# Layer 1 expert rows: tokens split into fp16 high and low parts before the DRAM store, and gathered rows turned by fp16 matmuls

A Trainium2 kernel in raw Bass, reviewed for correctness before it was run.

## The reference

~~~python
import numpy as np
import jax
import jax.numpy as jnp
def _softmax(x, axis=-1):
    return jax.nn.softmax(x, axis=axis)
def _gelu(x):
    return jax.nn.gelu(x, approximate=True)
def _silu(x):
    return jax.nn.silu(x)
def _sigmoid(x):
    return jax.nn.sigmoid(x)
def _layernorm(x, axis=-1, eps=1e-05):
    m = jnp.mean(x, axis=axis, keepdims=True)
    v = jnp.var(x, axis=axis, keepdims=True)
    return (x - m) / jnp.sqrt(v + eps)
def _scatter_add(tgt, idx, src, axis=0):
    return tgt.at[idx].add(src)
def _segment_sum(src, seg, n):
    return jax.ops.segment_sum(src, seg, n)
kernel_name = 'mk_xattn_ffn_d2_seqx_r4_99bfd0'
def setup_inputs(seed: int=0):
    np.random.seed(seed)
    _w = jnp.asarray
    def _rec_inputs():
        import jax
        import jax.numpy as jnp
        _rk = jax.random.key(seed)
        x = -0.0003929 + 0.9999 * jax.random.normal(jax.random.fold_in(_rk, 1), (8, 256, 256), jnp.float32)
        _lenS = 256 - jax.random.randint(jax.random.fold_in(_rk, 7), (8,), 0, max(1, 256 // 4) + 1, jnp.int32)
        _lenS2 = 256 - jax.random.randint(jax.random.fold_in(_rk, 8), (8,), 0, max(1, 256 // 4) + 1, jnp.int32)
        _ctx_1024P = jax.random.normal(jax.random.fold_in(_rk, 11), (8, 16, 256), jnp.float32)
        _ctx_1024c = jax.random.dirichlet(jax.random.fold_in(_rk, 511), 0.3 * jnp.ones((16,), jnp.float32), (8, 256))
        _ctx_1024t = jnp.einsum('bsk,bkd->bsd', _ctx_1024c, _ctx_1024P)
        _ctx_1024t = _ctx_1024t * jax.lax.rsqrt(jnp.mean(jnp.square(_ctx_1024t)) + 1e-12) * 0.953939
        ctx_1024 = 2.81802e-05 + 1.00001 * (_ctx_1024t + 0.3 * jax.random.normal(jax.random.fold_in(_rk, 611), (8, 256, 256), jnp.float32))
        return (x, ctx_1024)
    x, ctx_1024 = _rec_inputs()
    def _L0_xattn_setup():
        import jax, jax.numpy as jnp
        import numpy as np
        D_MODEL = 256
        NHEAD = 16
        WINDOW = 128
        key = jax.random.key(seed)
        ks = jax.random.split(key, 7)
        B, L, D = (4, 1024, D_MODEL)
        s = 0.02
        return {'q': jax.random.normal(ks[0], (B, L, D), jnp.float32), 'k': jax.random.normal(ks[1], (B, L, D), jnp.float32), 'v': jax.random.normal(ks[2], (B, L, D), jnp.float32), 'in_proj_w': jax.random.normal(ks[3], (3 * D, D), jnp.float32) * s, 'in_proj_b': jnp.zeros((3 * D,), jnp.float32), 'out_w': jax.random.normal(ks[4], (D, D), jnp.float32) * s, 'out_b': jnp.zeros((D,), jnp.float32)}
    _L0_xattn_all = _L0_xattn_setup()
    _L0_xattn_in = {k: v for k, v in _L0_xattn_all.items() if k in ('in_proj_w', 'in_proj_b', 'out_w', 'out_b')}
    del _L0_xattn_all
    def _L0_ffn_setup():
        import jax, jax.numpy as jnp
        import numpy as np
        D_MODEL = 256
        N_EXPERTS = 16
        TOP_K = 2
        EXPERT_DIM = 256
        SHARED_DIM = 512
        B, T = (2, 256)
        key = jax.random.key(seed)
        ks = jax.random.split(key, 7)
        std = 0.02
        return {'x': jax.random.normal(ks[0], (B, T, D_MODEL), dtype=jnp.float32), 'router_w': jax.random.normal(ks[1], (N_EXPERTS, D_MODEL), dtype=jnp.float32) * std, 'gate_up_w': jax.random.normal(ks[2], (N_EXPERTS, D_MODEL, 2 * EXPERT_DIM), dtype=jnp.float32) * std, 'down_w': jax.random.normal(ks[3], (N_EXPERTS, EXPERT_DIM, D_MODEL), dtype=jnp.float32) * std, 'shared_gate_w': jax.random.normal(ks[4], (SHARED_DIM, D_MODEL), dtype=jnp.float32) * std, 'shared_up_w': jax.random.normal(ks[5], (SHARED_DIM, D_MODEL), dtype=jnp.float32) * std, 'shared_down_w': jax.random.normal(ks[6], (D_MODEL, SHARED_DIM), dtype=jnp.float32) * std}
    _L0_ffn_all = _L0_ffn_setup()
    _L0_ffn_in = {k: v for k, v in _L0_ffn_all.items() if k in ('router_w', 'gate_up_w', 'down_w', 'shared_gate_w', 'shared_up_w', 'shared_down_w')}
    del _L0_ffn_all
    def _L1_xattn_setup():
        import jax, jax.numpy as jnp
        import numpy as np
        D_MODEL = 256
        N_HEADS = 16
        HEAD_DIM = D_MODEL // N_HEADS
        key = jax.random.key(seed)
        ks = jax.random.split(key, 10)
        B, Lq, Lkv = (4, 128, 512)
        s = 1.0 / np.sqrt(D_MODEL)
        return {'q': jax.random.normal(ks[0], (B, Lq, D_MODEL), jnp.float32), 'kv': jax.random.normal(ks[1], (B, Lkv, D_MODEL), jnp.float32), 'Wq': jax.random.normal(ks[2], (D_MODEL, D_MODEL), jnp.float32) * s, 'bq': jnp.zeros((D_MODEL,), jnp.float32), 'Wk': jax.random.normal(ks[3], (D_MODEL, D_MODEL), jnp.float32) * s, 'bk': jnp.zeros((D_MODEL,), jnp.float32), 'Wv': jax.random.normal(ks[4], (D_MODEL, D_MODEL), jnp.float32) * s, 'bv': jnp.zeros((D_MODEL,), jnp.float32), 'Wo': jax.random.normal(ks[5], (D_MODEL, D_MODEL), jnp.float32) * s, 'bo': jnp.zeros((D_MODEL,), jnp.float32)}
    _L1_xattn_all = _L1_xattn_setup()
    _L1_xattn_in = {k: v for k, v in _L1_xattn_all.items() if k in ('Wq', 'bq', 'Wk', 'bk', 'Wv', 'bv', 'Wo', 'bo')}
    del _L1_xattn_all
    def _L1_ffn_setup():
        import jax, jax.numpy as jnp
        import numpy as np
        N_EMBD = 256
        NUM_EXPERTS = 8
        TOP_K = 2
        D_FF = 4 * N_EMBD
        B, S = (4, 512)
        key = jax.random.key(seed)
        ks = jax.random.split(key, 7)
        scale = lambda fan_in: 1.0 / np.sqrt(fan_in)
        x = jax.random.normal(ks[0], (B, S, N_EMBD), dtype=jnp.float32)
        W_router = jax.random.normal(ks[1], (N_EMBD, NUM_EXPERTS), dtype=jnp.float32) * scale(N_EMBD)
        b_router = jnp.zeros((NUM_EXPERTS,), dtype=jnp.float32)
        W1 = jax.random.normal(ks[2], (NUM_EXPERTS, N_EMBD, D_FF), dtype=jnp.float32) * scale(N_EMBD)
        b1 = jnp.zeros((NUM_EXPERTS, D_FF), dtype=jnp.float32)
        W2 = jax.random.normal(ks[3], (NUM_EXPERTS, D_FF, N_EMBD), dtype=jnp.float32) * scale(D_FF)
        b2 = jnpp = jnp.zeros((NUM_EXPERTS, N_EMBD), dtype=jnp.float32)
        return {'x': x, 'W_router': W_router, 'b_router': b_router, 'W1': W1, 'b1': b1, 'W2': W2, 'b2': b2}
    _L1_ffn_all = _L1_ffn_setup()
    _L1_ffn_in = {k: v for k, v in _L1_ffn_all.items() if k in ('W_router', 'b_router', 'W1', 'b1', 'W2', 'b2')}
    del _L1_ffn_all
    return {'x': x, 'ctx_1024': ctx_1024, 'L0_xattn_in_proj_w': _L0_xattn_in['in_proj_w'], 'L0_xattn_in_proj_b': _L0_xattn_in['in_proj_b'], 'L0_xattn_out_w': _L0_xattn_in['out_w'], 'L0_xattn_out_b': _L0_xattn_in['out_b'], 'L0_ffn_router_w': _L0_ffn_in['router_w'], 'L0_ffn_gate_up_w': _L0_ffn_in['gate_up_w'], 'L0_ffn_down_w': _L0_ffn_in['down_w'], 'L0_ffn_shared_gate_w': _L0_ffn_in['shared_gate_w'], 'L0_ffn_shared_up_w': _L0_ffn_in['shared_up_w'], 'L0_ffn_shared_down_w': _L0_ffn_in['shared_down_w'], 'L1_xattn_Wq': _L1_xattn_in['Wq'], 'L1_xattn_bq': _L1_xattn_in['bq'], 'L1_xattn_Wk': _L1_xattn_in['Wk'], 'L1_xattn_bk': _L1_xattn_in['bk'], 'L1_xattn_Wv': _L1_xattn_in['Wv'], 'L1_xattn_bv': _L1_xattn_in['bv'], 'L1_xattn_Wo': _L1_xattn_in['Wo'], 'L1_xattn_bo': _L1_xattn_in['bo'], 'L1_ffn_W_router': _L1_ffn_in['W_router'], 'L1_ffn_b_router': _L1_ffn_in['b_router'], 'L1_ffn_W1': _L1_ffn_in['W1'], 'L1_ffn_b1': _L1_ffn_in['b1'], 'L1_ffn_W2': _L1_ffn_in['W2'], 'L1_ffn_b2': _L1_ffn_in['b2']}
def reference(x, ctx_1024, L0_xattn_in_proj_w, L0_xattn_in_proj_b, L0_xattn_out_w, L0_xattn_out_b, L0_ffn_router_w, L0_ffn_gate_up_w, L0_ffn_down_w, L0_ffn_shared_gate_w, L0_ffn_shared_up_w, L0_ffn_shared_down_w, L1_xattn_Wq, L1_xattn_bq, L1_xattn_Wk, L1_xattn_bk, L1_xattn_Wv, L1_xattn_bv, L1_xattn_Wo, L1_xattn_bo, L1_ffn_W_router, L1_ffn_b_router, L1_ffn_W1, L1_ffn_b1, L1_ffn_W2, L1_ffn_b2):
    import jax
    import jax.numpy as jnp
    def _L0_xattn_ref(q, k, v, in_proj_w, in_proj_b, out_w, out_b):
        import jax, jax.numpy as jnp
        import numpy as np
        D_MODEL = 256
        NHEAD = 16
        WINDOW = 128
        B, L, D = q.shape
        H, W = (NHEAD, WINDOW)
        hd = D // H
        nW = L // W
        Wq, Wk, Wv = (in_proj_w[:D], in_proj_w[D:2 * D], in_proj_w[2 * D:])
        bq, bk, bv = (in_proj_b[:D], in_proj_b[D:2 * D], in_proj_b[2 * D:])
        qp = (q @ Wq.T + bq).reshape(B, nW, W, H, hd)
        kp = (k @ Wk.T + bk).reshape(B, nW, W, H, hd)
        vp = (v @ Wv.T + bv).reshape(B, nW, W, H, hd)
        scale = 1.0 / np.sqrt(hd).astype(np.float32)
        scores = jnp.einsum('bnqhd,bnkhd->bnhqk', qp, kp) * scale
        attn = jax.nn.softmax(scores, axis=-1)
        out = jnp.einsum('bnhqk,bnkhd->bnqhd', attn, vp).reshape(B, L, D)
        return out @ out_w.T + out_b
    def _L0_ffn_ref(x, router_w, gate_up_w, down_w, shared_gate_w, shared_up_w, shared_down_w):
        import jax, jax.numpy as jnp
        import numpy as np
        D_MODEL = 256
        N_EXPERTS = 16
        TOP_K = 2
        EXPERT_DIM = 256
        SHARED_DIM = 512
        B, T = (2, 256)
        Bb, Tt, C = x.shape
        N = Bb * Tt
        E = gate_up_w.shape[0]
        logits = jnp.einsum('btc,ec->bte', x, router_w)
        top_vals, top_idx = jax.lax.top_k(logits, TOP_K)
        gates = jax.nn.sigmoid(top_vals)
        xf = x.reshape(N, C)
        sel = top_idx.reshape(N, TOP_K)
        gw = gates.reshape(N, TOP_K)
        w_full = jnp.zeros((N, E), dtype=x.dtype).at[jnp.arange(N)[:, None], sel].add(gw)
        gu = jnp.einsum('nc,ech->neh', xf, gate_up_w)
        gate, up = jnp.split(gu, 2, axis=-1)
        h = jax.nn.silu(gate) * up
        out_all = jnp.einsum('neh,ehc->nec', h, down_w)
        moe = jnp.einsum('ne,nec->nc', w_full, out_all).reshape(Bb, Tt, C)
        sg = jnp.einsum('btc,sc->bts', x, shared_gate_w)
        su = jnp.einsum('btc,sc->bts', x, shared_up_w)
        shared = jnp.einsum('bts,cs->btc', jax.nn.silu(sg) * su, shared_down_w)
        return moe + shared
    def _L1_xattn_ref(q, kv, Wq, bq, Wk, bk, Wv, bv, Wo, bo):
        import jax, jax.numpy as jnp
        import numpy as np
        D_MODEL = 256
        N_HEADS = 16
        HEAD_DIM = D_MODEL // N_HEADS
        B, Lq, _ = q.shape
        Lkv = kv.shape[1]
        qh = (q @ Wq.T + bq).reshape(B, Lq, N_HEADS, HEAD_DIM)
        kh = (kv @ Wk.T + bk).reshape(B, Lkv, N_HEADS, HEAD_DIM)
        vh = (kv @ Wv.T + bv).reshape(B, Lkv, N_HEADS, HEAD_DIM)
        scale = 1.0 / np.sqrt(HEAD_DIM).astype(np.float32)
        scores = jnp.einsum('bqhd,bkhd->bhqk', qh, kh) * scale
        attn = jax.nn.softmax(scores, axis=-1)
        ctx = jnp.einsum('bhqk,bkhd->bqhd', attn, vh).reshape(B, Lq, D_MODEL)
        out = ctx @ Wo.T + bo
        return out
    def _L1_ffn_ref(x, W_router, b_router, W1, b1, W2, b2):
        import jax, jax.numpy as jnp
        import numpy as np
        N_EMBD = 256
        NUM_EXPERTS = 8
        TOP_K = 2
        D_FF = 4 * N_EMBD
        B, S = (4, 512)
        Bv, Sv, D = x.shape
        flat_x = x.reshape(-1, D)
        T = flat_x.shape[0]
        logits = flat_x @ W_router + b_router
        top_vals, top_idx = jax.lax.top_k(logits, TOP_K)
        neg_inf = jnp.full_like(logits, -jnp.inf)
        sparse_logits = neg_inf.at[jnp.arange(T)[:, None], top_idx].set(top_vals)
        router_weights = jax.nn.softmax(sparse_logits, axis=-1)
        final_output = jnp.zeros_like(flat_x)
        for e in range(NUM_EXPERTS):
            expert_mask = jnp.any(top_idx == e, axis=-1)
            h = jax.nn.relu(flat_x @ W1[e] + b1[e])
            y = h @ W2[e] + b2[e]
            w = router_weights[:, e] * expert_mask.astype(x.dtype)
            final_output = final_output + y * w[:, None]
        return final_output.reshape(Bv, Sv, D)
    x = x + _L0_xattn_ref(_layernorm(x, axis=-1), ctx_1024, ctx_1024, L0_xattn_in_proj_w, L0_xattn_in_proj_b, L0_xattn_out_w, L0_xattn_out_b)
    x = x + _L0_ffn_ref(_layernorm(x, axis=-1), L0_ffn_router_w, L0_ffn_gate_up_w, L0_ffn_down_w, L0_ffn_shared_gate_w, L0_ffn_shared_up_w, L0_ffn_shared_down_w)
    x = x + _L1_xattn_ref(_layernorm(x, axis=-1), ctx_1024, L1_xattn_Wq, L1_xattn_bq, L1_xattn_Wk, L1_xattn_bk, L1_xattn_Wv, L1_xattn_bv, L1_xattn_Wo, L1_xattn_bo)
    x = x + _L1_ffn_ref(_layernorm(x, axis=-1), L1_ffn_W_router, L1_ffn_b_router, L1_ffn_W1, L1_ffn_b1, L1_ffn_W2, L1_ffn_b2)
    return x
_drawn_inputs = setup_inputs
def setup_inputs(seed=0):
    import zlib
    import numpy as np
    out = dict(_drawn_inputs(seed))
    spreads = {'L0_xattn_in_proj_b': (0.0, 0.1),
     'L0_xattn_out_b': (0.0, 0.1),
     'L1_xattn_bq': (0.0, 0.1),
     'L1_xattn_bk': (0.0, 0.1),
     'L1_xattn_bv': (0.0, 0.1),
     'L1_xattn_bo': (0.0, 0.1),
     'L1_ffn_b_router': (0.0, 0.1),
     'L1_ffn_b1': (0.0, 0.1),
     'L1_ffn_b2': (0.0, 0.1)}
    factors = {}
    for name, (base, spread) in spreads.items():
        noise = np.random.default_rng([zlib.crc32(name.encode()), seed]).standard_normal(out[name].shape)
        drawn = base * np.exp(spread * noise) if base else spread * noise
        out[name] = jnp.asarray(drawn.astype(out[name].dtype))
    for name, factor in factors.items():
        out[name] = (out[name] * factor).astype(out[name].dtype)
    return out
~~~

## The kernel before

This version passed the check below.

Parts that the change does not touch are left out, as marked.

~~~python
from contextlib import ExitStack
import concourse.bass as bass
from concourse import mybir
def xattn_moe_program(nc, a, out):
    F32, BF16, F16 = mybir.dt.float32, mybir.dt.bfloat16, mybir.dt.float16
    U32, I32 = mybir.dt.uint32, mybir.dt.int32
    ALU, ACT, AX = mybir.AluOpType, mybir.ActivationFunctionType, mybir.AxisListType
    ds = bass.ds
    P = 128
    N, D = a["x"].shape
    T = N // P
    KD = D // P
    TC = 4
    CW = TC * P
    NC = T // TC
    H, HD = 16, 16
    HB = P // HD
    PARTS = 2
    QK = [(0, 0), (0, 1), (1, 0)]
    KR = len(QK) * HD
    AS = 16.0
    SHIFT = 32768.0
    STACKS = 2 * len(QK)
    SCALE = float(HD) ** -0.5
    EPS = 1e-5
    V1 = HD + 1
    KV = [1, 2]
    NE = [16, 8]
    NS = [47, 39]
    QUAD = 4
    SPREAD = [[0, 1, 3, 4, 4], [0, 2, 3, 4, 5, 7, 8]]
    GROUPS = NC
    SH = 512
    SHB = SH // P
    UPW = [512, 1024]
    HK = [2, 8]
    WCOL = [KD * UPW[l] + HK[l] * D for l in range(2)]
    PIECES = 16
    PER = [PIECES // e for e in NE]
    PCOL = [WCOL[l] // PER[l] for l in range(2)]
    WS = 64.0
    HS = [64.0, 1.0]
    PASSES = [(0, 0), (1, 0), (0, 1)]
    assert all(s * P >= 2 * N + (e - 1) * (P - 1) for s, e in zip(NS, NE))
    STEPS = lambda n: [1 << i for i in range((n - 1).bit_length())]
    ctx = ExitStack()
    with ctx:
        def sb(name, shape, dt=F32):
            return ctx.enter_context(nc.sbuf_tensor(name, shape, dt))
        def sem(name):
            return ctx.enter_context(nc.semaphore(name))
        def dram(name, shape, dt):
            return nc.dram_tensor(name, shape, dt, kind="Internal").ap()
        TOKENS = 48 * P
# ... lines 55 to 68 left out
        EARLY = (NC - 1) * TC
# ... lines 70 to 74 left out
        INV_AT = [16896, 25856]
# ... lines 76 to 92 left out
        ROWS = [4, 2]
# ... lines 94 to 102 left out
        RESULTS = [4, 2]
# ... lines 104 to 113 left out
        ORDER = [[(q - FIRST0) % PIECES for q in range(PIECES)], [11, 0, 2, 1, 4, 3, 6, 5, 8, 7, 10, 9, 12, 14, 13, 15]]
# ... lines 115 to 124 left out
        NEED1 = {3: 8, 4: 10, 5: 12, 6: 13, 7: 14, 8: 15}
        up_home = sb("up_home", [P, 2, KD, D])
        sh_homes = [[att_w[:, 0], att_w[:, 1]], [up_home[:, 0], up_home[:, 1]]]
        sh_parts = [[home.bitcast(F16) for home in of] for of in sh_homes]
        SPLIT = [1, 2, 3, 4, 5, 6]
        BY_DVE = [q for q in range(PIECES) if q not in SPLIT]
        wqk = [arena4[:, 2048:3072].rearrange("p (w k d) -> p w k d", w=2, k=KD), up_home[:]]
        bqk_raw, bqk = sb("bqk_raw", [P, 2, KD]), sb("bqk", [P, 2, KD])
        far = arena4[0:16, 3072:3584].bitcast(F16)
        stats = sb("stats", [P, TC, 6])
        mean_var = sb("mean_var", [P, TC, 2])
        var_eps, std, rstd = (sb(n, [P, TC]) for n in ("var_eps", "std", "rstd"))
        neg_max = [sb(f"neg_max{u}", [P, H]) for u in range(2)]
        neg_maxT = sb("neg_maxT", [H, P], F16)
        att_raw = arena[:, 20480:20992]
        inv_den = sb("inv_den", [P, H, 1])
        logits = sb("logits", [P, T, 16])
        top = sb("top", [P, T, 8])
        top_i = sb("top_i", [P, T, 8], U32)
        idx_f = sb("idx_f", [P, 2, T, 1])
        scratch = [arena[:, 16896:19456], arena[:, 24576:25856]]
        hots = [[scratch[l][:, T * NE[l] * i:T * NE[l] * (i + 1)] for i in range(6)] for l in range(2)]
        over2 = [scratch[l][:, T * NE[l] * 6:(T * 6 + 16) * NE[l]].rearrange("p (e c) -> p e c", c=16) for l in range(2)]
        tiles_e, end0, end1, base = (sb(n, [P, 16]) for n in ("tiles_e", "end0", "end1", "base"))
        slot_f = sb("slot_f", [P, 2, T])
        slot = sb("slot", [P, 2, T], I32)
        le2 = [scratch[l][:, (T * 6 + 16) * NE[l]:(T * 6 + 16 + NS[l]) * NE[l]].rearrange("p (s e) -> p s e", e=NE[l]) for l in range(2)]
        exp_f = sb("exp_f", [P, 48])
        expert = sb("expert", [P, 48], I32)
        packed_f = sb("packed_f", [P, 48])
        packed = sb("packed", [P, 48], I32)
# ... lines 156 to 167 left out
        bank = ctx.enter_context(nc.psum_tensor("bank", [P, 8, 512], F32))
        trT = bank[:, 0:2]
        kP, vP, qP = bank[:, 2:4], bank[:, 4:6], bank[:, 6:8]
        keysP = [[kP] * NC, [kP, trT, kP, kP]]
        mx = [bank[:, 0], bank[:, 1]]
        sc = [bank[:, 2:4], bank[:, 4:6]]
        attP, misc = bank[:, 6], bank[:, 7]
        spare = bank[:, 4]
        rP = [bank[:, 6], bank[:, 7]]
        trR = bank[:, 4:6]
        posP, cntP = bank[:, 4], bank[:, 5]
        invP, gateP = cntP, posP
        sgP, suP = [bank[:, 0], bank[:, 1]], [bank[:, 2], bank[:, 3]]
        sdP = bank[:, 6:8]
        lowP = [bank[:, 0:2], bank[:, 2:4]]
        upP = [bank[:, 2 * u:2 * u + 2] for u in range(2)]
        yP = [bank[:, 4 + u, 0:D] for u in range(2)]
        rowsTP = [bank[:, 6 + u, 0:D] for u in range(2)]
        once = {n: sem(n) for n in ("consts_in", "ones_set", "far_set", "far_in", "w_in", "wqk_in", "wqk_ready", "gates_ready", "cnt_mm", "iota_ready", "bias_step", "sum_in")}
        x_in = [sem(f"x_in{c}") for c in range(min(NC, 2))]
        def block_sems(l):
            names = """var_ready sd_ready xn_ready bo_added k_mm v_mm tr_mm q_mm k_hi xT_ready q_hi
                kparts_ready qparts_ready v_ready chunk_step
                max_mm max_read nmt_mm nm_ready shift_in sc_mm exp_done pv_mm raw_ready ott_mm norm_step
                norm_done at_mm atT_ready op_mm x_att
                r_mm lg_ready xn_kept
                step routed
                w_hi w_lo xt_mm rows_hi rowsT_ready up_mm hid_a hidT_ready dn_mm y_ready x_ffn""".split()
            s = {n: sem(f"{n}_{l}") for n in names}
            s["k_in"], s["q_in"] = ([sem(f"{n}_in{u}_{l}") for u in range(2)] for n in "kq")
            s["ctx_in"] = [sem(f"ctx_in{u}_{l}") for u in range(1 if l else 2)]
            if l == 0:
                s["hid_v"] = sem("hid_v_0")
            else:
# ... lines 202 to 211 left out
        B = [block_sems(l) for l in range(2)]
# ... lines 213 to 273 left out
        W_IN, WQK_IN, CONSTS_IN = [6 * 16, 11 * 16], [16, 4 * 16], 3 * 16
# ... lines 275 to 293 left out
        COUNTED, INVERTED = [2, 4], [3, 5]
        GATED = 6
# ... lines 296 to 443 left out
        def _(pe):
# ... lines 445 to 572 left out
            def first_maxima(l, lo, hi):
                s, KW = B[l], KV[l]
                HM = H // (4 * KW)
# ... lines 576 to 596 left out
            def attend(l):
                s = B[l]
                KW = KV[l]
                NM = 4 * KW
                HM = H // NM
                NP = 2 * KW
# ... lines 603 to 750 left out
            def dispatch(l):
# ... lines 752 to 754 left out
                mm(posP[:, 0:T * E], ltri, hot[:, 0:T * E], start=True, stop=True)
                mm(cntP[:, 0:T * E], ones, hot[:, 0:T * E], start=True, stop=True).then_inc(once["cnt_mm"], 1)
            def take_high(q, half):
                s, n = B[1], 2 * SPLIT.index(q) + half
# ... lines 759 to 808 left out
            def experts(l):
                s, S = B[l], NS[l]
                UB, KW = UPW[l] // P, HK[l]
# ... lines 812 to 818 left out
                def experts_of(i, n):
                    digits = pe.value_load(packed[0:1, ds(i, 1)], min_val=0, max_val=NE[l] ** (QUAD + 2) - 1)
                    each = 4 * WCOL[l]
                    return [pe.snap((digits // NE[l] ** k) % NE[l] * each, min_val=0, max_val=(NE[l] - 1) * each) for k in range(n)]
                def place_of(second, part, lo):
                    if l == 0:
                        return 2 * (part * PCOL[0] + second * KD * UPW[0] + lo)
                    return 2 * ((second * 2 + part) * PCOL[1] + lo)
                def weights(e, second, part, lo, n):
                    return wts_bytes[:, ds(e + place_of(second, part, lo), 2 * n)].bitcast(F16)
                def find_first(e, m, k):
# ... lines 830 to 834 left out
                PER_BLOCK = len(PASSES) * KD
# ... lines 836 to 839 left out
                    if e is not None:
                        for k in range(-(-m * KW // UB), -(-(m + 1) * KW // UB)):
                            find_second(e, k)
                def first_alone(e, u):
                    for m in range(UB):
                        if m == 0:
                            find_block(e, None, 0)
                        if m + 1 < UB:
                            find_block(e, None, m + 1)
                        for n in range(m * PER_BLOCK, (m + 1) * PER_BLOCK):
                            first_product(e, u, n)
                def may_turn(i, w):
                    pe.wait_ge(rows_in[w % ROWS[l]], rows_landed(l, i, w % ROWS[l]))
                    after(pe, s["rowsT_ready"], i - 1)
                def turn_rows(i, w):
                    for k in range(KD):
                        last = tr(rowsTP[w % 2][:, k * P:(k + 1) * P], rows[l][w % ROWS[l]][:, k * P:(k + 1) * P], ident)
                    last.then_inc(s["xt_mm"], 1)
                def may_multiply(i):
                    pe.wait_ge(s["rowsT_ready"], i + 1)
                    if l == 0:
                        after(pe, s["hid_v"], i - 1)
                    else:
                        after(pe, s["hid_a"], (i - 1) * 2)
                n_first, n_second = UB * len(PASSES) * KD, KW * len(PASSES)
                def first_product(e, u, n):
                    m, (w, x), k = n // (len(PASSES) * KD), PASSES[n // KD % len(PASSES)], n % KD
                    last = mm(upP[u][:, m // (UB // 2), m % (UB // 2) * P:(m % (UB // 2) + 1) * P],
                              weights(e, 0, w, k * UPW[l] + m * P, P), rowsT[l][u][x][:, k],
                              start=n % (len(PASSES) * KD) == 0, stop=n % (len(PASSES) * KD) == len(PASSES) * KD - 1)
                    if (n + 1) % (n_first // 2) == 0:
# ... lines 871 to 951 left out
        def _(act):
            fn = nc.scalar.activation
            def scale_weights(l, lo, hi):
                fn(wqk[l][:, lo:hi].rearrange("p w k (a r s) -> p (w k a) r s", r=HD, s=4),
                   att_w[:, lo:hi].rearrange("p w k (a s r) -> p (w k a) r s", s=4, r=HD), ACT.Copy, scale=AS).then_inc(once["wqk_ready"], 1)
            def scale_bias():
                fn(bqk[:].rearrange("p b m -> p (b m)"), bqk_raw[:].rearrange("p b m -> p (b m)"), ACT.Copy, scale=AS).then_inc(once["wqk_ready"], 1)
# ... lines 959 to 1053 left out
            def attend(l):
                s = B[l]
                KW = KV[l]
                NP = 2 * KW
                def step(i, u):
                    first = isinstance(i, int) and i == 0
                    for p in range(NP):
# ... lines 1061 to 1065 left out
                        else:
                            after(act, s["pv_mm"], 2 * (i - 1) + half + 1)
                            dst = probs[p]
                        fn(dst.rearrange("p (b w) -> p b w", b=2), sc[p % 2], ACT.Exp, scale=SCALE / AS ** 2).then_inc(s["exp_done"], 1)
                        if p == max(NP - 2, 1) and not first:
                            copy_attention(i - 1)
                    if isinstance(i, int) and 12 <= i < 12 + (1 if l else FIRST0):
                        cut_high(l, i - 12)
                    if isinstance(i, int) and i == T - 1:
                        act.wait_ge(s["var_ready"], NC + 1)
                        fn(early_std, early_var, ACT.Sqrt).then_inc(s["sd_ready"], 1)
                    act.wait_ge(s["pv_mm"], 2 * (i + 1))
                    after(act, s["ott_mm"], i)
                    fn(att_raw, attP, ACT.Copy).then_inc(s["raw_ready"], 1)
                def copy_attention(i):
                    act.wait_ge(s["at_mm"], i + 1)
                    after(act, s["op_mm"], i)
                    fn(attT[:].rearrange("p k t -> p (k t)"), misc[:, 0:D], ACT.Copy).then_inc(s["atT_ready"], 1)
                act.wait_ge(s["kparts_ready"], NC)
                act.wait_ge(s["qparts_ready"], NC)
# ... lines 1086 to 1088 left out
            def route(l):
                s = B[l]
                def turned(c, u):
                    act.wait_ge(s["tr_mm"], NC + c + 1)
                    if l == 0:
                        after(act, s["r_mm"], c - 1)
                        act.wait_ge(sh["p_lo"], c + 1)
                        fn(xnf[u], trR, ACT.Copy).then_inc(s["xT_ready"], 1)
                        act.wait_ge(s["xT_ready"], NC + c + 1)
                        fn(xs[c][0], xnf[u], ACT.Copy).then_inc(sh["p_hi"], 1)
                    else:
                        after(act, s["r_mm"], c - 1)
                        fn(xnT[u], trR, ACT.Copy).then_inc(s["xT_ready"], 1)
                for c in range(NC):
                    turned(c, c % 2)
                    if l and c == 0:
                        cut_high(1, 1)
                    if c == 0:
                        act.wait_ge(s["var_ready"], NC + 2)
                        fn(std[:], var_eps[:], ACT.Sqrt).then_inc(s["sd_ready"], 1)
                    if l == 0 and c:
                        shared_gate(0, c - 1)
            def make_gates(l):
                s = B[l]
                act.wait_ge(s["routed"], 1)
                if l == 0:
                    fn(gates[:], top[:, :, 0:2], ACT.Sigmoid).then_inc(once["gates_ready"], 1)
                else:
                    fn(gap[:], gap[:], ACT.Exp).then_inc(once["gates_ready"], 1)
            def shared_gate(c, m):
                act.wait_ge(sh["gu_mm"], (c * SHB + m) * 2 + 1)
                after(act, sh["hid"], c * SHB + m - 1)
                fn(sh_act[:, (m % 2) * 512:(m % 2 + 1) * 512], sgP[m % 2], ACT.Silu, scale=1 / WS).then_inc(sh["act"], 1)
            def shared():
                behind = {2: [2, 3], 3: [4], 4: [5], 6: [6], 7: [7], 8: [8, 9], 10: [10], 12: [11, 12], 13: [13], 14: [14], 15: [15]}
                for g in range(2, NC * SHB):
                    if g > 2:
                        shared_gate(g // SHB, g % SHB)
                    for q in behind.get(g, []):
                        if ORDER[0][q] == 10:
                            act.wait_ge(B[0]["xn_kept"], NC * 16)
                        if ORDER[0][q] == INV_AT[0] // PCOL[0]:
                            act.wait_ge(once["cnt_mm"], INVERTED[0])
# ... lines 1132 to 1134 left out
            def cut_high(l, q):
# ... lines 1136 to 1138 left out
                else:
                    act.wait_ge(s["w_staged"][LANDED1[q]], 16 * (LANDED1.count("ahead") if LANDED1[q] == "ahead" else LANDED1[:q + 1].count(LANDED1[q])))
                fn(wts[l][:, ds(ORDER[l][q] * 2, 1)].rearrange("p o c -> p (o c)"), staged[l][q], ACT.Copy, scale=WS).then_inc(s["w_hi"], 1)
            def keep_low(q, half):
                s, n = B[1], 2 * SPLIT.index(q) + half
                act.wait_ge(s["half_mm"], n + 1)
                low = wts[1][:, ORDER[1][q] * 2 + 1, half * 1024:(half + 1) * 1024]
                fn(low.rearrange("p (b c) -> p b c", b=2), lowP[half], ACT.Copy, scale=WS).then_inc(s["half_low"], 1)
            def cut_rest1():
                cut_high(1, 2)
# ... lines 1149 to 1155 left out
                keep_low(2, 1)
                act.wait_ge(B[1]["xn_kept"], NC * 16)
                cut_high(1, 6)
                keep_low(3, 0)
                cut_high(1, 7)
                keep_low(3, 1)
                keep_low(4, 0)
                keep_low(4, 1)
                cut_high(1, 8)
                keep_low(5, 0)
                keep_low(5, 1)
                keep_low(6, 0)
                keep_low(6, 1)
                row_parts(1, 0, 0)
                row_parts(1, 1, 1)
                cut_high(1, 9)
            def row_parts(l, i, u):
                s = B[l]
                act.wait_ge(s["xt_mm"], i + 1)
                after(act, s["up_mm"], 2 * (i - 1))
                fn(rowsT[l][u][0].rearrange("p k t -> p (k t)"), rowsTP[u], ACT.Copy).then_inc(s["rows_hi"], 1)
            def experts0():
                s, S = B[0], NS[0]
                def step(i, u):
                    if not (isinstance(i, int) and i + 2 >= S):
                        row_parts(0, i + 2, u)
                    if isinstance(i, int) and i == S - 3:
                        scale_projection1()
                    if not (isinstance(i, int) and i + 1 >= S):
                        gate(i + 1, 1 - u)
                def gate(i, u):
                    act.wait_ge(s["up_mm"], 2 * i + 1)
                    after(act, s["hid_v"], i - 1)
                    fn(gate_act[u], upP[u][:, 0, 0:D], ACT.Silu, scale=1 / WS).then_inc(s["hid_a"], 1)
                row_parts(0, 0, 0)
                row_parts(0, 1, 1)
# ... lines 1192 to 1234 left out
        def _(dve):
# ... lines 1236 to 1238 left out
            def normalise(l, c, u, chain, n, free):
# ... lines 1240 to 1244 left out
                chain.then(last)
                v.tensor_scalar(var_eps[:], mean_var[:, :, 1], EPS, None, ALU.add).then_inc(B[l]["var_ready"], 1)
                dve.wait_ge(B[l]["sd_ready"], n + 1)
                chain.then(v.reciprocal(rstd[:], std[:]))
                free()
                for t in range(TC):
                    last = v.tensor_scalar(xn[u][:, t], x_res[:, ds(c * TC + t, 1)].rearrange("p o d -> p (o d)"),
                                           mean_var[:, t, 0:1], rstd[:, t:t + 1], ALU.subtract, ALU.mult)
                last.then_inc(B[l]["xn_ready"], 1)
            def number_slots():
                dve.wait_ge(once["consts_in"], CONSTS_IN)
                v.memset(iota_c[:, 0:1], -1.0)
                v.tensor_scalar(minus[:], ident, -1 / WS, None, ALU.mult)
                dve.wait_ge(once["cnt_mm"], 1)
                v.tensor_copy(iota_b[:], bank[:, 6, 0:P]).then_inc(once["iota_ready"], 1)
                v.tensor_copy(pcol[:], bank[:, 7, 0:1]).then_inc(once["iota_ready"], 1)
                dve.wait_ge(once["iota_ready"], 2)
                v.tensor_copy(inv_val[:, :, 0], pcol[:].to_broadcast([P, 2 * T])).then_inc(once["iota_ready"], 1)
                v.tensor_copy(inv_val[:, :, 1], iota_b[:, TOKENS // P:TOKENS // P + 2 * T]).then_inc(once["iota_ready"], 1)
                v.tensor_scalar(own_row[:], iota_s, float(P), pcol[:], ALU.mult, ALU.add).then_inc(once["iota_ready"], 1)
                dve.wait_ge(once["iota_ready"], 5)
            def project(l):
# ... lines 1267 to 1272 left out
                chain = Steps(dve, s["chunk_step"])
                def prepare(c, u, between=None):
                    if l:
                        combine(0, c)
# ... lines 1277 to 1324 left out
            def first_maxima(l, lo, hi):
                s, KW = B[l], KV[l]
                HM = H // (4 * KW)
# ... lines 1328 to 1334 left out
            def attend(l):
                s = B[l]
                KW = KV[l]
                NM = 4 * KW
                HM = H // NM
# ... lines 1340 to 1345 left out
                def keep_maxima(i):
                    dve.wait_ge(s["nmt_mm"], i + 1)
                    after(dve, s["shift_in"], i * 16)
                    v.tensor_scalar(neg_maxT[:], (attP if l else mx[1])[0:H, 0:P], 1 / SHIFT, None, ALU.mult).then_inc(s["nm_ready"], 1)
                def divide(i):
                    dve.wait_ge(s["ott_mm"], i + 1)
# ... lines 1352 to 1355 left out
                    v.tensor_tensor(att[:].rearrange("p (h d) -> p h d", h=H), sums[:, :, 0:HD],
                                    inv_den[:].to_broadcast([P, H, HD]), ALU.mult).then_inc(s["norm_done"], 1)
                def add(i):
                    dve.wait_ge(s["op_mm"], i + 1)
# ... lines 1360 to 1362 left out
                def step(i, u):
# ... lines 1364 to 1390 left out
                    if left == 1:
# ... lines 1392 to 1395 left out
                        chain.then(last)
                        v.tensor_scalar(early_var, early_mean_var[:, :, 1], EPS, None, ALU.add).then_inc(s["var_ready"], 1)
                    if left == 0:
                        chain.n += 1
# ... lines 1400 to 1410 left out
                def apply(c, of, r):
                    for t in range(TC):
                        last = v.tensor_scalar(xn_all[l][c][:, t], x_res[:, c * TC + t], of[:, t, 0:1], r[:, t:t + 1], ALU.subtract, ALU.mult)
                    last.then_inc(s["xn_ready"], 1)
                maxima(1, 1, 0, NM)
                for i in range(T):
# ... lines 1417 to 1424 left out
                chain.then(last)
                v.tensor_scalar(var_eps[:], mean_var[:, :, 1], EPS, None, ALU.add).then_inc(s["var_ready"], 1)
                dve.wait_ge(s["sd_ready"], NC + 2)
                chain.then(v.reciprocal(rstd[:], std[:]))
                apply(NC - 1, mean_var, rstd)
            def route(l):
# ... lines 1431 to 1433 left out
                    if l == 0:
                        tokens_low(c)
                        if c:
                            shared_hidden(0, c - 1)
                    dve.wait_ge(s["r_mm"], c + 1)
                    v.tensor_tensor(logits[:, ds(c * TC, TC), 0:E], rP[u][:, 0:TC * E].rearrange("p (t e) -> p t e", t=TC),
                                    router_b[:, 0:E].rearrange("p (o e) -> p o e", o=1).to_broadcast([P, TC, E]),
                                    ALU.add).then_inc(s["lg_ready"], 1)
                    dve.wait_ge(s["lg_ready"], c + 1)
                    for t in range(c * TC, (c + 1) * TC):
                        last = v.max(top[:, t], logits[:, t, 0:E])
                    chain.then(last)
                    for t in range(c * TC, (c + 1) * TC):
                        last = v.max_index(top_i[:, t], top[:, t], logits[:, t, 0:E])
                    chain.then(last)
                in_chunks(step)
            def dispatch(l):
                s, E, S = B[l], NE[l], NS[l]
                chain = own[l]
                hot1, hot2, hot, cnt, run0, run1 = hots[l]
                over, le = over2[l], le2[l]
                by_e = lambda x: x.rearrange("p (t o) -> p t o", o=1).to_broadcast([P, T, E])
                over_t = lambda x: x.rearrange("p (o e) -> p o e", o=1).to_broadcast([P, T, E])
                h1, h2, ha, cn, r0, r1 = (x[:, 0:T * E].rearrange("p (t e) -> p t e", t=T)
                                          for x in (hot1, hot2, hot, cnt, run0, run1))
                if l == 0:
                    dve.wait_ge(s["xn_kept"], NC * 16)
                    chain.then(v.tensor_copy(idx_f[:, 0], top_i[:, :, 0:1]))
                    v.tensor_copy(idx_f[:, 1], top_i[:, :, 1:2]).then_inc(s["routed"], 1)
                    dve.wait_ge(s["routed"], 1)
                else:
                    chain.then(v.tensor_copy(idx_f[:, 0], top_i[:, :, 0:1]))
                    chain.then(v.tensor_copy(idx_f[:, 1], top_i[:, :, 1:2]))
                    v.tensor_tensor(gap[:], top[:, :, 1], top[:, :, 0], ALU.subtract).then_inc(s["routed"], 1)
                v.tensor_tensor(h1, over_t(iota_e[:, 0:E]), idx_f[:, 0].to_broadcast([P, T, E]), ALU.is_equal)
                chain.then(v.tensor_tensor(h2, over_t(iota_e[:, 0:E]), idx_f[:, 1].to_broadcast([P, T, E]), ALU.is_equal))
# ... lines 1470 to 1538 left out
            def inverse(l):
# ... lines 1540 to 1545 left out
                def columns(lo, hi):
                    v.tensor_tensor(inv_col[l][:, lo:hi], iota_b[:].rearrange("p (o b) -> p o b", o=1).to_broadcast([P, hi - lo, P]),
                                    of_slot(1, P, lo, hi), ALU.is_equal)
                if l == 0:
                    shared_hidden(2, 0)
                    cut_low(0, 8)
                    cut_low(0, 9)
                    shared_add(1)
                    columns(0, n // 2)
                    shared_hidden(2, 1)
                    columns(n // 2, n)
                    shared_hidden(2, 2)
                    cut_low(0, 10)
                    shared_hidden(2, 3)
                else:
                    columns(0, n)
                chain.then(v.tensor_tensor(inv_one[l], iota_b[:, 0:S].rearrange("p (o s) -> p o s", o=1).to_broadcast([P, n, S]), of_slot(0, S), ALU.is_equal))
                if l == 0:
                    shared_hidden(3, 0)
                inverse_values(l, inv_val).then_inc(s["routed"], 1)
            def inverse_read(l):
                s, chain, S = B[l], own[l], NS[l]
                dve.wait_ge(once["cnt_mm"], INVERTED[l])
                p_of, tile_of = invP[:, 0:S], invP[:, S:2 * S]
                v.scalar_tensor_tensor(out=pad[0][:, 0:S], in0=tile_of, scalar=0.0, in1=own_row[:, 0:S], op0=ALU.is_equal, op1=ALU.mult)
                if l:
                    v.tensor_scalar(pad[1][:, 0:S], tile_of, 0.0, float(N), ALU.is_equal, ALU.mult)
                chain.then(v.tensor_scalar(at_f[:, 0:S], tile_of, float(P), None, ALU.mult))
                chain.then(v.tensor_tensor(at_f[:, 0:S], at_f[:, 0:S], p_of, ALU.add))
                chain.then(v.tensor_tensor(put_i[:, 0:S], at_f[:, 0:S], pad[0][:, 0:S], ALU.add))
                last = v.tensor_scalar(get_i[:, 0:S], put_i[:, 0:S], N - 1, None, ALU.bitwise_and)
# ... lines 1577 to 1580 left out
            def shared_low(w):
                dve.wait_ge(sh["p_hi"], w + 1)
                v.scalar_tensor_tensor(out=sh_parts[w][1], in0=(sh_gate, sh_up)[w], scalar=WS, in1=sh_parts[w][0],
                                       op0=ALU.mult, op1=ALU.subtract).then_inc(sh["p_lo"], 1)
            def tokens_low(c):
                dve.wait_ge(sh["p_hi"], 3 + c)
                v.tensor_tensor(xs[c][1], xnf[c % 2], xs[c][0], ALU.subtract).then_inc(sh["p_lo"], 1)
            def shared_hidden(c, m):
                dve.wait_ge(sh["gu_mm"], (c * SHB + m) * 2 + 2)
                dve.wait_ge(sh["act"], c * SHB + m + 1)
                if m == 0:
                    after(dve, sh["d_mm"], c - 1)
                v.tensor_tensor(sh_hid[c % 2][:, m], suP[m % 2], sh_act[:, (m % 2) * 512:(m % 2 + 1) * 512], ALU.mult).then_inc(sh["hid"], 1)
            def shared_add(c):
                dve.wait_ge(sh["d_mm"], c + 1)
                x = x_res[:, ds(c * TC, TC)].rearrange("p (b t) d -> p b (t d)", b=2)
                v.scalar_tensor_tensor(out=x, in0=sdP, scalar=1 / WS, in1=x, op0=ALU.mult, op1=ALU.add).then_inc(sh["x"], 1)
            def cut_low(l, q):
                s = B[l]
                dve.wait_ge(s["w_hi"], q + 1)
                high, low = (wts[l][:, ds(ORDER[l][q] * 2 + part, 1)].rearrange("p o c -> p (o c)") for part in range(2))
                v.scalar_tensor_tensor(out=low, in0=staged[l][q], scalar=WS, in1=high, op0=ALU.mult, op1=ALU.subtract).then_inc(s["w_lo"], 1)
            def row_parts(l, i, u):
                s = B[l]
                dve.wait_ge(s["rows_hi"], i + 1)
                v.tensor_tensor(rowsT[l][u][1].rearrange("p k t -> p (k t)"), rowsTP[u], rowsT[l][u][0].rearrange("p k t -> p (k t)"),
                                ALU.subtract).then_inc(s["rowsT_ready"], 1)
            def hidden_parts(l, h, dst, count):
                s = B[l]
                v.tensor_copy(dst[0], h).then_inc(s["hidT_ready"], 1)
                dve.wait_ge(s["hidT_ready"], 2 * count + 1)
                v.tensor_tensor(dst[1], h, dst[0], ALU.subtract).then_inc(s["hidT_ready"], 1)
            def keep_result(l, i, w):
                s, u, n = B[l], w % 2, RESULTS[l]
                dve.wait_ge(s["dn_mm"], i + 1)
                after(dve, s["y_stored"][w % n], (i // n) * 16)
                if l == 0:
                    v.tensor_scalar(y_rows[w], yP[u], 1 / (WS * HS[0]), None, ALU.mult).then_inc(s["y_ready"], 1)
                else:
                    dve.wait_ge(s["b2_in"][u], (i // 2 + 1) * 16)
                    v.scalar_tensor_tensor(out=y_rows[u], in0=yP[u], scalar=1 / (WS * HS[1]), in1=b2_row[u],
                                           op0=ALU.mult, op1=ALU.add).then_inc(s["y_step"], 1)
                    dve.wait_ge(s["y_step"], i + 1)
                    v.tensor_scalar(y_rows[u], y_rows[u], slot_gate[:, ds(i, 1)], None, ALU.mult).then_inc(s["y_ready"], 1)
            def experts(l):
                s, S = B[l], NS[l]
                def hidden0(i, u):
# ... lines 1628 to 1630 left out
                    v.scalar_tensor_tensor(out=hid[:, 0:D], in0=upP[u][:, 1, 0:D], scalar=HS[0] / WS, in1=gate_act[u],
                                           op0=ALU.mult, op1=ALU.mult).then_inc(s["hid_v"], 1)
                    dve.wait_ge(s["hid_v"], i + 1)
                    after(dve, s["dn_mm"], i - 1)
# ... lines 1635 to 1660 left out
            def combine(l, g):
# ... lines 1662 to 1665 left out
                for i in range(2):
                    for t in range(g * T // GROUPS, (g + 1) * T // GROUPS):
                        last = v.scalar_tensor_tensor(out=x_res[:, t], in0=y_got[g][:, i, t - g * TC], scalar=gates[:, t, i:i + 1],
                                                      in1=x_res[:, t], op0=ALU.mult, op1=ALU.add)
                        if i == 1:
                            last.then_inc(s["x_ffn"], 1)
                    if i == 0:
                        chain.then(last)
                dve.wait_ge(s["x_ffn"], (g + 1) * T // GROUPS)
            for l in range(2):
                project(l)
# ... lines 1677 to 1701 left out
        def _(pool):
            pool.memset(att_raw, 0.0).then_inc(once["ones_set"], 1)
            pool.memset(far, SHIFT).then_inc(once["far_set"], 1)
            for l in range(2):
                s = B[l]
                if l == 0:
                    pool.memset(v_all[:, :, :, HD:V1].rearrange("p t h o -> p (t h) o"), 1.0).then_inc(once["ones_set"], 1)
                pool.wait_ge(once["bias_step"], l * 5 + 4)
                pool.wait_ge(s["qparts_ready"], NC)
                def add_bias(c, u):
                    pool.wait_ge(s["xn_ready"], c + 1)
                    x = x_res[:, ds(c * TC, TC)]
                    pool.tensor_tensor(x, x, bvo[:, 1:2].to_broadcast([P, TC, D]), ALU.add).then_inc(s["bo_added"], 1)
                in_pairs(pool, NC, add_bias)
                def keep_sum(c):
                    pool.wait_ge(s["x_att"], (c + 1) * TC)
                    pool.dma_start(by_token(out, c), x_res[:, c * TC:(c + 1) * TC]).then_inc(once["sum_in"], 16)
                if l:
                    for c in range(NC - 1):
                        keep_sum(c)
                for c in range(NC):
                    pool.wait_ge(s["xn_ready"], NC + c + 1)
                    pool.dma_start(by_token(xn_d[l], c), xn_all[l][c]).then_inc(s["xn_kept"], 16)
                if l:
                    keep_sum(NC - 1)
                S = NS[l]
                pool.wait_ge(s["xn_kept"], NC * 16)
                pool.wait_ge(s["routed"], 5)
                if l:
                    pool.wait_ge(once["sum_in"], NC * 16)
                if l == 0:
                    pool.wait_ge(s["w_lo"], 14)
                def get(i):
                    after(pool, s["xt_mm"], i + 1 - ROWS[l])
                    pool.indirect_dma_start(rows[l][i % ROWS[l]], None, xn_d[l],
                                            bass.IndirectOffsetOnAxis(ap=get_i[:, i:i + 1], axis=0)).then_inc(rows_in[i % ROWS[l]], 16)
                def put(i):
                    pool.wait_ge(s["y_ready"], i + 1)
                    if l == 0:
                        pool.indirect_dma_start(y_d, bass.IndirectOffsetOnAxis(ap=put_i[:, i:i + 1], axis=0),
                                                y_rows[i % 4], None).then_inc(s["y_stored"][i % 4], 16)
                        return
                    after(pool, s["y_stored"][1 - i % 2], (i + 1) // 2 * 16)
                    pool.indirect_dma_start(out, bass.IndirectOffsetOnAxis(ap=put_i[:, i:i + 1], axis=0),
                                            y_rows[i % 2], None, bounds_check=N - 1, oob_is_err=False, compute_op=ALU.add).then_inc(s["y_stored"][i % 2], 16)
                BEHIND = 5 if l else 7
                ONES_AT = 5
                for i in range(S + BEHIND):
# ... lines 1750 to 1753 left out
                    if l == 0 and i == ONES_AT:
                        pool.wait_ge(sh["hid"], NC * SHB)
                        pool.memset(v_all[:, :, :, HD:V1].rearrange("p t h o -> p (t h) o"), 1.0).then_inc(once["ones_set"], 1)
                if l == 0:
                    pool.memset(far, SHIFT).then_inc(once["far_set"], 1)
def kernel(**inputs):
    import numpy as np
# ... lines 1761 to 1793 left out
    aps = {k: nc.dram_tensor(f"in_{k}", v.shape, mb.dt.from_np(v.dtype), kind="ExternalInput").ap() for k, v in arrays.items()}
    out = nc.dram_tensor("out", (shape[0] * shape[1], d), mb.dt.float32, kind="ExternalOutput").ap()
# ... lines 1796 to 1799 left out
~~~

## The change

In layer 1 the normalised tokens are cut once into an fp16 high part and an fp16 remainder, and the pair is stored in the same 1 KiB DRAM row that held the fp32 token. The gathered row then arrives already split, so the tensor engine can turn it with four fp16 matmuls against the `minus` diagonal instead of fp32 transposes. ScalarE and VectorE only rescale the two halves by `-WS` on the way out of PSUM. Two staging buffers in the arena, alternating by chunk, hold the pairs while they are stored.

~~~diff
--- before.py
+++ after.py
@@ -136,8 +136,11 @@
         var_eps, std, rstd = (sb(n, [P, TC]) for n in ("var_eps", "std", "rstd"))
         neg_max = [sb(f"neg_max{u}", [P, H]) for u in range(2)]
         neg_maxT = sb("neg_maxT", [H, P], F16)
         att_raw = arena[:, 20480:20992]
+        parts_home = [arena[:, 25856 + 1024 * u:25856 + 1024 * (u + 1)] for u in range(2)]
+        token_parts = [home.bitcast(F16).rearrange("p (t v d) -> p t v d", t=TC, v=2) for home in parts_home]
+        row_pairs = [bvo[:, u].bitcast(F16) for u in range(2)]
         inv_den = sb("inv_den", [P, H, 1])
         logits = sb("logits", [P, T, 16])
         top = sb("top", [P, T, 8])
         top_i = sb("top_i", [P, T, 8], U32)
@@ -182,8 +185,9 @@
         lowP = [bank[:, 0:2], bank[:, 2:4]]
         upP = [bank[:, 2 * u:2 * u + 2] for u in range(2)]
         yP = [bank[:, 4 + u, 0:D] for u in range(2)]
         rowsTP = [bank[:, 6 + u, 0:D] for u in range(2)]
+        pairsTP = [[bank[:, 6 + u, D * part:D * (part + 1)] for part in range(2)] for u in range(2)]
         once = {n: sem(n) for n in ("consts_in", "ones_set", "far_set", "far_in", "w_in", "wqk_in", "wqk_ready", "gates_ready", "cnt_mm", "iota_ready", "bias_step", "sum_in")}
         x_in = [sem(f"x_in{c}") for c in range(min(NC, 2))]
         def block_sems(l):
             names = """var_ready sd_ready xn_ready bo_added k_mm v_mm tr_mm q_mm k_hi xT_ready q_hi
@@ -851,8 +855,15 @@
                 def may_turn(i, w):
                     pe.wait_ge(rows_in[w % ROWS[l]], rows_landed(l, i, w % ROWS[l]))
                     after(pe, s["rowsT_ready"], i - 1)
                 def turn_rows(i, w):
+                    if l:
+                        for part in range(2):
+                            for k in range(KD):
+                                last = mm(pairsTP[w % 2][part][:, k * P:(k + 1) * P], row_pairs[w % 2][:, part * D + k * P:part * D + (k + 1) * P],
+                                          minus[:], start=True, stop=True)
+                        last.then_inc(s["xt_mm"], 1)
+                        return
                     for k in range(KD):
                         last = tr(rowsTP[w % 2][:, k * P:(k + 1) * P], rows[l][w % ROWS[l]][:, k * P:(k + 1) * P], ident)
                     last.then_inc(s["xt_mm"], 1)
                 def may_multiply(i):
@@ -1107,8 +1118,17 @@
                         act.wait_ge(s["var_ready"], NC + 2)
                         fn(std[:], var_eps[:], ACT.Sqrt).then_inc(s["sd_ready"], 1)
                     if l == 0 and c:
                         shared_gate(0, c - 1)
+                    if l:
+                        tokens_high(c)
+            def tokens_high(c):
+                s = B[1]
+                act.wait_ge(s["xn_ready"], NC + c + 1)
+                act.wait_ge(s["pv_mm"], 2 * T)
+                after(act, s["xn_kept"], (c - 1) * 16)
+                after(act, s["x_ffn"], 2 * c)
+                fn(token_parts[c % 2][:, :, 0], xn_all[1][c], ACT.Copy).then_inc(s["x_ffn"], 1)
             def make_gates(l):
                 s = B[l]
                 act.wait_ge(s["routed"], 1)
                 if l == 0:
@@ -1172,9 +1192,10 @@
             def row_parts(l, i, u):
                 s = B[l]
                 act.wait_ge(s["xt_mm"], i + 1)
                 after(act, s["up_mm"], 2 * (i - 1))
-                fn(rowsT[l][u][0].rearrange("p k t -> p (k t)"), rowsTP[u], ACT.Copy).then_inc(s["rows_hi"], 1)
+                turned, scale = (pairsTP[u][0], -WS) if l else (rowsTP[u], 1.0)
+                fn(rowsT[l][u][0].rearrange("p k t -> p (k t)"), turned, ACT.Copy, scale=scale).then_inc(s["rows_hi"], 1)
             def experts0():
                 s, S = B[0], NS[0]
                 def step(i, u):
                     if not (isinstance(i, int) and i + 2 >= S):
@@ -1445,8 +1466,14 @@
                     chain.then(last)
                     for t in range(c * TC, (c + 1) * TC):
                         last = v.max_index(top_i[:, t], top[:, t], logits[:, t, 0:E])
                     chain.then(last)
+                    if l:
+                        rest_of_tokens(c)
+                def rest_of_tokens(c):
+                    dve.wait_ge(s["x_ffn"], 2 * c + 1)
+                    high, low = (token_parts[c % 2][:, :, part] for part in range(2))
+                    v.tensor_tensor(low, xn_all[1][c], high, ALU.subtract).then_inc(s["x_ffn"], 1)
                 in_chunks(step)
             def dispatch(l):
                 s, E, S = B[l], NE[l], NS[l]
                 chain = own[l]
@@ -1557,8 +1584,9 @@
                     shared_hidden(2, 2)
                     cut_low(0, 10)
                     shared_hidden(2, 3)
                 else:
+                    dve.wait_ge(s["xn_kept"], NC * 16)
                     columns(0, n)
                 chain.then(v.tensor_tensor(inv_one[l], iota_b[:, 0:S].rearrange("p (o s) -> p o s", o=1).to_broadcast([P, n, S]), of_slot(0, S), ALU.is_equal))
                 if l == 0:
                     shared_hidden(3, 0)
@@ -1602,8 +1630,11 @@
                 v.scalar_tensor_tensor(out=low, in0=staged[l][q], scalar=WS, in1=high, op0=ALU.mult, op1=ALU.subtract).then_inc(s["w_lo"], 1)
             def row_parts(l, i, u):
                 s = B[l]
                 dve.wait_ge(s["rows_hi"], i + 1)
+                if l:
+                    v.tensor_scalar(rowsT[l][u][1].rearrange("p k t -> p (k t)"), pairsTP[u][1], -WS, None, ALU.mult).then_inc(s["rowsT_ready"], 1)
+                    return
                 v.tensor_tensor(rowsT[l][u][1].rearrange("p k t -> p (k t)"), rowsTP[u], rowsT[l][u][0].rearrange("p k t -> p (k t)"),
                                 ALU.subtract).then_inc(s["rowsT_ready"], 1)
             def hidden_parts(l, h, dst, count):
                 s = B[l]
@@ -1719,10 +1750,13 @@
                 if l:
                     for c in range(NC - 1):
                         keep_sum(c)
                 for c in range(NC):
-                    pool.wait_ge(s["xn_ready"], NC + c + 1)
-                    pool.dma_start(by_token(xn_d[l], c), xn_all[l][c]).then_inc(s["xn_kept"], 16)
+                    if l:
+                        pool.wait_ge(s["x_ffn"], 2 * (c + 1))
+                    else:
+                        pool.wait_ge(s["xn_ready"], NC + c + 1)
+                    pool.dma_start(by_token(xn_d[l], c), parts_home[c % 2].rearrange("p (t d) -> p t d", t=TC) if l else xn_all[l][c]).then_inc(s["xn_kept"], 16)
                 if l:
                     keep_sum(NC - 1)
                 S = NS[l]
                 pool.wait_ge(s["xn_kept"], NC * 16)
~~~

## The check

The check is the build for the chip, then a run in the instruction-level simulator with its race detector on. The run must end, and the outputs must be finite and agree with the reference within bounds. The ways it can end:

A. it passes
B. a data race: two accesses to the same memory (SBUF, PSUM or DRAM) that nothing orders, a PSUM bank conflict among them
C. a semaphore race: a wait that different increments can meet, or an increment or clear that is not ordered with a wait and can change what the wait sees
D. deadlock or hang: instructions wait on each other for ever, whether the build finds the cycle, the simulator stops, or the run times out
E. NaN or inf turns up in an output or on the way
F. wrong values: finite, but they differ from the reference by more than the check allows
G. a read of memory that was never written or still holds another tile's data, or an access out of bounds
H. the build refuses the kernel: no space, an operand or instruction that the hardware rules do not allow, or a check of the builder such as low-precision accumulation
I. the chip stops the program with an error

## The review, before the run

**Layout.** `token_parts` is `p (t v d)` in fp16, so each token has 256 high values and then 256 low values, exactly 256 fp32 words. The store moves those bytes as fp32, and `row_pairs[...][:, part * D + k * P:...]` reads them back in the same order. This relies on `rows[1]` being the two halves of `bvo`, which `ROWS[1] = 2` fits but no shown line proves.

**Numerics.** The product with -1/64 and the later factor -64 are powers of two, so both parts return exactly. The low part has the same precision as the old subtraction. This takes `minus` to be fp16. Its existing definition, `-1 / WS` times the identity, fits its use on fp16 weight parts. Safe.

**PSUM.** `pairsTP[u]` fills banks 6 and 7, 512 columns each. Every matmul has `start=True` and nothing accumulates, so the cleared written-bits do no harm. `up` uses banks 0–3 and `y` banks 4–5. ACT reads after `xt_mm`, and DVE reads after `rows_hi`. PE rewrites only after `after(pe, s["rowsT_ready"], i - 1)`, which covers both readers. Safe.

**`rowsT[1]`.** ACT waits for `up_mm` of trip i-2, and DVE follows through `rows_hi`. Safe.

**`x_ffn` of block 1.** The visible code leaves it unused before this change. ACT raises it to 2c+1, and DVE waits for that and raises it to 2c+2. ACT then waits for `2 * c` on the next chunk. The increments alternate strictly and end at 8. Pool's `2 * (c + 1)` is met only by both parts of chunk c. Safe.

**Deadlock.** `turned(c)` precedes `tokens_high(c)`, so the router result DVE needs does not depend on the new wait. Pool reaches the stores after `x_att` 12, which attention supplies. No cycle found.

**Arena 25856–27904.** If `inv_col[1]` is fp16, it takes 32·128/2 = 2048 words from `INV_AT[1]`, exactly this range. `inverse` now waits for `xn_kept` at `NC * 16`, the full total, before overwriting it. Attention use of the range is closed by `pv_mm` at `2 * T`, if the range holds the probabilities. The omitted lines leave a small doubt.

**`xn_all[1]`.** Its later reuse waits for all of `xn_kept`, which now implies all `x_ffn`. Safe.

**Reuse of the two staging buffers: least trusted.** Chunk 2 rewrites `parts_home[0]`, so it needs store 0 finished. The only guard is `after(act, s["xn_kept"], (c - 1) * 16)`, a wait for 16.

All four stores increment the same `xn_kept`. Pool issues store 1 as soon as `x_ffn` reaches 4, without waiting for store 0. `x_ffn` reaches 4 after `rest_of_tokens(1)`, which nothing orders after ACT's wait. Stores 0 and 1 can therefore both be in flight while ACT waits for 16.

The Trainium skill's page "DMA: Bandwidth & Descriptors" says a DMA's 16 increments come from engines that finish independently. It adds that issue from one queue does not order completions, and it asks for one semaphore per in-flight slot. Eight increments from each store, or all 16 from store 1, would satisfy the wait; with the mixed count store 0 may still be reading. Chunk 3 has the same fault: 32 can be met with store 2 contributing.

`after(act, s["x_ffn"], 2 * c)` does not help, because it speaks of the producers and not of the stores.

The surrounding code avoids this shape. `rows_in[i % ROWS[l]]` and `y_stored[i % 4]` have one semaphore per slot, though Pool issues all those DMAs. `xn_kept` and `sum_in` were waited on only at their totals. The old kernel stored straight from four separate `xn_all` chunks and needed no partial wait.

The race detector should object to the ambiguous wait. It could instead name the overwrite of `parts_home[0]` against store 0. The simulated values may well be right.

A 13%, B 11%, C 67%, D 2%, E 1%, F 2%, G 1%, H 3%, I 0%

Forecast: C

## The result

The version failed with a semaphore race.

~~~text
SemaphoreRace: Pool (I-15574) increments semaphore 214:xn_kept_1 from 16 to 32 and is not ordered after Activation (I-11489)'s wait for it >= 16, which can be met by Pool (I-15572) (incremented it to 16) and also by this update: on hardware the wait may pass after either.
~~~

## The repair

A later version passed the same check. Against the failing version:

~~~diff
--- before.py
+++ after.py
@@ -1747,18 +1747,19 @@
                 def keep_sum(c):
                     pool.wait_ge(s["x_att"], (c + 1) * TC)
                     pool.dma_start(by_token(out, c), x_res[:, c * TC:(c + 1) * TC]).then_inc(once["sum_in"], 16)
                 if l:
                     for c in range(NC - 1):
                         keep_sum(c)
                 for c in range(NC):
                     if l:
                         pool.wait_ge(s["x_ffn"], 2 * (c + 1))
+                        after(pool, s["xn_kept"], c * 16)
                     else:
                         pool.wait_ge(s["xn_ready"], NC + c + 1)
                     pool.dma_start(by_token(xn_d[l], c), parts_home[c % 2].rearrange("p (t d) -> p t d", t=TC) if l else xn_all[l][c]).then_inc(s["xn_kept"], 16)
                 if l:
                     keep_sum(NC - 1)
                 S = NS[l]
                 pool.wait_ge(s["xn_kept"], NC * 16)
                 pool.wait_ge(s["routed"], 5)
                 if l:
~~~

## Why

**The fault.** The change makes the four layer 1 stores use two staging buffers in turn, `parts_home[c % 2]`. Chunk 2 therefore rewrites the buffer that store 0 reads, and chunk 3 the one that store 1 reads. The guard on reuse in `tokens_high` is `after(act, s["xn_kept"], (c - 1) * 16)`. All four stores raise that one semaphore through `.then_inc(s["xn_kept"], 16)`.

With `NC = 4`, the guard asks for 0 or less at c = 0 and c = 1, for 16 at c = 2 and for 32 at c = 3. The only other ScalarE wait shown on this semaphore is `act.wait_ge(B[1]["xn_kept"], NC * 16)`, which is 64. The Activation wait for 16 in the message is therefore the one at c = 2. The Pool increment to 16 is store 0, and the one from 16 to 32 is store 1.

**The order of events.**
1. Pool waits for `x_ffn` 2 and issues store 0. It then waits for `x_ffn` 4 and issues store 1. In the failing version nothing between the two waits for store 0 to finish.
2. `x_ffn` reaches 4 through `rest_of_tokens(1)`, which does not depend on ScalarE's c = 2 wait. Store 1 can be in flight before, during or after that wait.
3. The wait for 16 is meant to say that store 0 is finished. Increments of store 1 can also make up the 16. This is what the message says: the wait can be met by either update.

The second new guard, `after(act, s["x_ffn"], 2 * c)`, says only that the earlier chunks' parts were written. It says nothing of the stores that read them.

By the code, the wait for 32 at c = 3 has the same weakness. Store 2 needs only `x_ffn` 6, so it can overlap store 1. The message names only the first case.

**The repair.** The one new line is `after(pool, s["xn_kept"], c * 16)`, placed before each layer 1 store. At c = 1 it holds store 1 until all 16 increments of store 0 have arrived. ScalarE's wait for 16 can then be met by store 0 alone. At c = 2 it holds store 2 until 32, so the wait for 32 means that stores 0 and 1 are both finished.

This cures the fault. Each partial value of `xn_kept` now stands for a known set of finished stores, so the buffer reuse is ordered as well as the semaphore. The price is that layer 1 stores no longer overlap each other.

Two trips of the new line do no work for this fault. At c = 0 the target is 0. At c = 3 the target is 48, but store 3 already follows `x_ffn` 8, which follows ScalarE's wait for 32; every other wait shown on this semaphore either comes before store 3 or is for the total of 64. A version without that last trip was not run. One semaphore per buffer would also remove the ambiguity and would let two stores overlap; it was not run.

**Not settled.** The evidence does not show whether the detector would also have reported a memory race on `parts_home`, or whether the simulated outputs were right. The body of `after` is among the lines left out; its uses with zero and negative counts suggest that it waits only for positive ones.

## On a chip

It could do harm on a chip: if part of store 1's increments completed the 16 early, ScalarE, and VectorE behind it, could overwrite `parts_home[0]` while store 0 was still reading, and wrong token parts could land in `xn_d[1]`. This rests on the Trainium skill's page "DMA: Bandwidth & Descriptors", which reports stale data measured on trn2 when two DMAs in flight shared one semaphore; this kernel was not run on a chip.

## The review in hindsight

The forecast was right, and so was the place. The deciding step was to ask what the wait for 16 proves once store 1 can be in flight: "Pool issues store 1 as soon as `x_ffn` reaches 4, without waiting for store 0." From that followed "Eight increments from each store, or all 16 from store 1, would satisfy the wait", which fits the message's two updates and its value of 16; the mixed count is the case described under On a chip.

The review also dismissed the guard that looks like cover, `after(act, s["x_ffn"], 2 * c)`, because it counts producers and not stores. The comparison with `rows_in[i % ROWS[l]]` and `y_stored[i % 4]` pointed to the convention that the change broke.

Its claim about chunk 3 follows from the code, and the repair covers it, but the message does not show it. Its remark that the simulated values "may well be right" was not tested.

## What to carry to other kernels

When a change turns separate buffers into a rotating pair, look at every semaphore that used to be awaited only at its total and is now awaited at a partial count. A partial count means that a given DMA has finished only if every later DMA on the same semaphore is issued after the counted increments have arrived, or after the wait; issue from one queue does not ensure that. Either hold each DMA until the earlier ones have completed, as the repair here does, or give each in-flight buffer its own semaphore, as the Trainium skill advises. A wait on the producers' semaphore does not stand in for a wait on the DMA that reads the buffer.
